# A change to a kernel

A Trainium2 kernel in raw Bass. Each change is traced through the code before it is run; then its result is given, and at the end why.

## The inputs

From the reference program:

~~~python
kernel_name = 'mk_gps_d1_gnn_r32_2ffeb4'
~~~

The reference program's inputs, by name, type and shape:

~~~text
x: float32 [512, 1024]
src: int32 [8192]
dst: int32 [8192]
L0_gnn_W_hh: float32 [2048, 1024]
L0_gnn_b_hh: float32 [1024]
L0_gnn_W_oo: float32 [2048, 1024]
L0_gnn_b_oo: float32 [1024]
L0_gnn_W_ho: float32 [2048, 1024]
L0_gnn_b_ho: float32 [1024]
L0_gnn_W_a: float32 [1024, 1]
L0_gnn_b_a: float32 [1]
L0_gnn_W_hn: float32 [2048, 1024]
L0_gnn_b_hn: float32 [1024]
L0_gnn_W_on: float32 [2048, 1024]
L0_gnn_b_on: float32 [1024]
L0_mix_w_qkv: float32 [1024, 3072]
L0_mix_b_qkv: float32 [3072]
L0_mix_w_proj: float32 [1024, 1024]
L0_mix_b_proj: float32 [1024]
L0_ffn_ln1_g: float32 [1024]
L0_ffn_ln1_b: float32 [1024]
L0_ffn_w1: float32 [128, 1024]
L0_ffn_b1: float32 [128]
L0_ffn_ln2_g: float32 [128]
L0_ffn_ln2_b: float32 [128]
L0_ffn_w2: float32 [1024, 128]
L0_ffn_b2: float32 [1024]
~~~

## The kernel

This version passes the check below. Parts that the changes do not touch are left out, as marked.

~~~python
import numpy as np
import concourse.bass as bass
from concourse import mybir
F32 = mybir.dt.float32
F32R = mybir.dt.float32r
BF16 = mybir.dt.bfloat16
FP16 = mybir.dt.float16
I32 = mybir.dt.int32
U32 = mybir.dt.uint32
ALU = mybir.AluOpType
ACT = mybir.ActivationFunctionType
AX = mybir.AxisListType
RMAX = bass.bass_isa.ReduceOp.max
RADD = bass.bass_isa.ReduceOp.add
P = 128
N = 512
D = 1024
# ... lines 18 to 20 left out
MT = N // P
KT = D // P
CW = 512
# ... lines 24 to 26 left out
E_HH, E_OO = 256, 1280
T_HO = (E - E_HH - E_OO) // P
T_OO = E_OO // P
T_RAW = T_HO + T_OO
NB = N // P
S_HO = T_HO + NB - 1
S_OO = T_OO + NB - 1
T_GATHERED = S_HO + S_OO
UT = T_GATHERED + E_HH // P
PLACE = 13
LN_EPS = 1e-5
ROUND = 12582912.0
# ... lines 39 to 51 stand in the diff
ROWS.update({c: [1, 2, 3] for c in (ON0, ON1, BON0, BON1)})
ROWS.update({c: [0, 1] for c in HH})
FIRST = {}
_n = 0
for _c in range(CHUNKS):
    FIRST[_c] = _n
# ... lines 58 to 64 left out
SLOTS = 5
LAG = 2
SECOND = 5
PACKED = 12
WORDS = (T_GATHERED + PACKED - 1) // PACKED
ADDED_HERE = list(range(T_GATHERED))
HEAD = 4
# ... lines 72 to 75 left out
       [("z", a, j) for a in range(2) for j in range(4)]
# ... lines 77 to 88 stand in the diff
    table_d = nc.dram_tensor("edge_tables", (2 * 2 * N, D), F32, kind="Internal").ap()
# ... lines 90 to 95 left out
        at = place[0]
# ... lines 97 to 99 left out
    def sb(name, shape, dt, at=None):
        size = int(np.prod(shape[1:])) * mybir.dt.size(dt)
        return nc.alloc_sbuf_tensor_at(name, shape, dt, offset=region(size) if at is None else at)
    xT_hi = sb("xT_hi", [P, KT, N], F32R)
    at_xT_lo = region(KT * N * 4)
    xT_lo = sb("xT_lo", [P, KT, N], F32R, at_xT_lo)
    A_raw = sb("A_raw", [P, NB, N], F32, at_xT_lo)
    raw = sb("w_raw", [P, 2, HALF], F32)
    at_w_hi = region(RING * HALF * 4)
    w_hi = sb("w_hi", [P, RING, HALF], F32R, at_w_hi)
# ... lines 110 to 121 left out
    xn_raw = sb("xn_raw", [P, MT, D], F32, at_b)
    top = sb("top", [P, MT, D], F32, at_b)
    q8 = [sb(f"q8_{m}", [P, D], BF16, at_b + 4096 * m) for m in range(MT)]
    q8T = [sb(f"q8T_{m}", [P, KT, P], BF16, at_b + 4096 * m + 2048) for m in range(MT)]
# ... lines 126 to 134 stand in the diff
    y2 = [sb(f"y2_{m}", [P, H], F32, at_stage + 1024 * m + 512) for m in range(MT)]
    at_big = region(32768 + 16384)
# ... lines 137 to 144 stand in the diff
    ho_values = sb("ho_values", [P, T_HO, 2, S_HO], FP16, at_big + 16384)
    oo_values = sb("oo_values", [P, T_OO, 2, S_OO], FP16, at_big + 16384 + 11456)
    xn_hi = [sb(f"xn_hi{k}", [P, MT, P], F32R, at_big + 4096 * k) for k in range(KT)]
    xn_lo = [sb(f"xn_lo{k}", [P, MT, P], F32R, at_big + 4096 * k + 2048) for k in range(KT)]
    x2 = sb("x2", [P, MT, D], F32, at_big)
    hbuf = sb("hbuf", [P, MT, D], F32, at_big + 16384)
    at_q = region(8192)
# ... lines 152 to 168 left out
    dst_sorted = sb("dst_sorted", [P, T_GATHERED], F32, at_q + 6400)
# ... lines 170 to 175 stand in the diff
    oT_hi = [sb(f"oT_hi{k}", [P, N], F32R, (at_b + 8192, at_big + 40960)[k // 4] + 2048 * (k % 4))
             for k in range(KT)]
    oT_lo = [sb(f"oT_lo{k}", [P, N], F32R, (at_q, at_b)[k // 4] + 2048 * (k % 4)) for k in range(KT)]
    at_kv = region(8192)
    feat_src_lo = sb("feat_src_lo", [P, KT, E_HH], F32R, at_kv)
# ... lines 181 to 187 stand in the diff
    b1_bc = sb("b1_bc", [P, H], F32, at_kv + 4096)
# ... lines 189 to 194 left out
    at_bhl = region(4096)
# ... lines 196 to 203 stand in the diff
    z0 = sb("z0", [P, KT, P], F32, at_bhl)
# ... lines 205 to 207 left out
    zeros = sb("zeros", [P, P], FP16)
# ... lines 209 to 212 left out
    src_f = sb("src_f", [P, UT], F32)
    dst_f = sb("dst_f", [P, UT], F32)
# ... lines 215 to 217 left out
    place_of = sb("place_of", [P, 1 + NB], F32)
    far_dst = sb("far_dst", [P, T_GATHERED], F32)
    dst_t = sb("dst_t", [P, P], FP16)
# ... lines 221 to 226 stand in the diff
    rden = sb("rden", [P, NB], F32)
    logit_hh = sb("logit_hh", [P, 2, 2], F32)
    logit = sb("logit", [P, UT], F32)
    mx_e = sb("max_of_edge", [P, UT], F32)
    ex = sb("ex", [P, UT], F32)
    ex16 = sb("ex16", [P, UT], FP16)
    ex_hi = sb("ex_hi", [P, UT], F32)
    ex_lo = sb("ex_lo", [P, UT], F32)
# ... lines 235 to 248 left out
    bank_high = nc.alloc_psum_tensor("bank_high", [P, NB, CW], F32)
    bank = [t[:, i, :] for t in (bank_low, bank_high) for i in range(NB)]
    def sem(name):
        return nc.alloc_semaphore(name)
# ... lines 253 to 268 left out
    w_lo_done = sem("w_lo_done")
    seeded = sem("seeded")
    prod_ready = sem("prod_ready")
    evac_done = sem("evac_done")
    stage_stored = [sem(f"stage_stored{s}") for s in range(2)]
# ... lines 274 to 290 left out
    row_added_here = sem("row_added_here")
    first_halves = sem("first_halves")
    edge_dot = sem("edge_dot")
# ... lines 294 to 306 left out
    oT_lo_done = sem("oT_lo_done")
    places_ready = sem("places_ready")
# ... lines 309 to 313 left out
    parts_ready = sem("parts_ready")
# ... lines 315 to 320 stand in the diff
    hot_dst_done = sem("hot_dst_done")
    hot_src_done = sem("hot_src_done")
    hot_done = sem("hot_done")
    hot_lo_done = sem("hot_lo_done")
# ... lines 325 to 330 stand in the diff
    z_psum = sem("z_psum")
# ... lines 332 to 334 left out
    bhn1_loaded = sem("bhn1_loaded")
# ... lines 336 to 343 stand in the diff
    bot_evac = sem("bot_evac")
# ... lines 345 to 358 left out
    dve_step = sem("dve_step")
# ... lines 360 to 377 left out
# ... lines 378 to 384 stand in the diff
        for i in range(len(ROWS[c])):
            if c in HH:
                bank_of[c, i] = (4 if c in (HHT0, HHB0) else 6) + i
            else:
                b = bank_of[c, i] = turn % 4
                turn += 1
# ... lines 391 to 398 stand in the diff
        for i in range(len(ROWS[c])):
            if c == HHT0:
                key = (T4, 2)
            elif c == HHT1 or bank_free[c, i][0] < c - 1:
# ... lines 403 to 409 stand in the diff
        return seed_order.index((c, i)) + 1
    def seeds_to(c):
        return sum(len(ROWS[b]) for b in BIASED if b < c)
    def stored_no(c):
        return sum(len(ROWS[b]) for b in STORED if b < c)
# ... lines 415 to 417 left out
    def _(sp):
        def load_x(m):
            sp.dma_start(x_in[:, m, :], x[m]).then_inc(x_loaded[m], 16)
        def load_half(c, h):
            sp.dma_start(raw[:, h, :], wt[WEIGHTS[c], :, h * HALF:(h + 1) * HALF]).then_inc(raw_loaded[h], 16)
# ... lines 423 to 436 stand in the diff
# ... lines 437 to 439 left out
        sp.dma_start(w1_raw[:, :], w1).then_inc(w12_loaded, 16)
# ... lines 441 to 444 left out
        for m in range(MT):
            sp.wait_ge(xn_ready, m + 1)
            sp.dma_start(xn_d[m], xn[:, m, :]).then_inc(xn_stored, 16)
        def load_next(c, h):
            sp.wait_ge(w_lo_done, 2 * (c - 1) + h + 1)
            load_half(c, h)
# ... lines 451 to 460 stand in the diff
                n = TABLES.index(c)
                for m in range(MT):
                    store(m % 2, table_tiles[2 * (n // 4) + 1 - n % 4 // 2, m, :, (n % 2) * CW:(n % 2 + 1) * CW], was_read(c, m))
            elif c in STORED:
                dram = mix_d if c in (PR0, PR1) else top_d
                col = 0 if c in (HN0, ON0, PR0) else CW
                for i, m in enumerate(ROWS[c]):
# ... lines 468 to 482 stand in the diff
        sp.dma_start(g1_bc[:, :], ln1_g.partition_broadcast(P)).then_inc(bc_loaded, 16)
        sp.dma_start(bb1_bc[:, :], ln1_b.partition_broadcast(P)).then_inc(bc_loaded, 16)
        sp.dma_start(b2_bc[:, :], b2.partition_broadcast(P)).then_inc(bc_loaded, 16)
# ... lines 486 to 491 stand in the diff
        for j, m in enumerate(ORDER):
            sp.wait_ge(o_done, 2 * (j + 1))
            sp.dma_start(out[m], hbuf[:, m, :]).then_inc(out_stored, 16)
        sp.wait_ge(out_stored, 16 * MT)
    @block.gpsimd
    def _(pool):
# ... lines 498 to 546 left out
        for t in range(T_GATHERED + LAG):
# ... lines 548 to 561 left out
            if u >= 0 and u not in ADDED_HERE:
                s = u % SLOTS
# ... lines 564 to 573 stand in the diff
# ... lines 574 to 582 left out
    def _(act):
# ... lines 584 to 593 left out
        def step(ins):
            steps[0] += 1
            ins.then_inc(act_step, 1)
            act.wait_ge(act_step, steps[0])
        def hi_half(c, h):
            if h == 0:
                act.wait_ge(prod_ready, FIRST[c - 1] + HEAD)
            elif c == BON1:
                act.wait_ge(prod_ready, FIRST[BON0] + HEAD)
            else:
                act.wait_ge(first_halves, c)
            act.wait_ge(raw_loaded[h], 16 * (c + 1))
            act.activation(w_half(c, h)[0], raw[:, h, :], ACT.Copy).then_inc(w_hi_done, 1)
# ... lines 607 to 617 left out
        def evac_stage(n, slot, free, b):
            act.wait_ge(prod_ready, n + 1 + HEAD)
            if not (isinstance(free, int) and free == 0):
                act.wait_ge(stage_stored[slot], free)
            act.activation(stage[:, slot, :], bank[b][:, :], ACT.Copy).then_inc(evac_done, 1)
        def seed(c, i):
            for nc_, ni in seeds.get((c, i), ()):
                act.wait_ge(bias_loaded, 16 * (BIASED.index(nc_) + 1))
                if nc_ in HH:
                    act.wait_ge(hh_open, 1)
                else:
                    act.wait_ge(*was_read(*bank_free[nc_, ni]))
                act.activation(bank[bank_of[nc_, ni]][:, :], bias_bc[:, :], ACT.Copy).then_inc(seeded, 1)
                if (nc_, ni) == seed_order[seeds_to(nc_ + 1) - 1] and nc_ != BIASED[-1]:
                    act.wait_ge(seeded, seeds_to(nc_ + 1))
                    load_bias(BIASED.index(nc_) + 1)
# ... lines 634 to 680 left out
        def exponents():
            act.wait_ge(ex_asked, 1)
            act.activation(ex[:, :], ex[:, :], ACT.Exp).then_inc(ex_done, 1)
        def hot_tiles(first, end):
# ... lines 685 to 698 stand in the diff
            if c == T4:
                split_feat(0)
# ... lines 701 to 707 stand in the diff
            if c == T4:
# ... lines 709 to 716 left out
            if c == K1:
# ... lines 718 to 732 stand in the diff
                    hot_tiles(*HOT_BEFORE[c, i])
# ... lines 734 to 738 left out
                elif c in (V0, V1):
                    act.wait_ge(prod_ready, n + 1 + HEAD)
                    act.activation(vbuf[:, m, :, 0:P], bank[bank_of[c, i]][:, :].rearrange("p (j e) -> p j e", j=4), ACT.Copy).then_inc(evac_done, 1)
                elif c in (Q0, Q1):
# ... lines 743 to 749 stand in the diff
                if (c, i) in ((HN0, 0), (ON0, 0), (ON0, 2)):
# ... lines 751 to 777 stand in the diff
# ... lines 778 to 797 left out
    def _(dve):
        steps = [0]
        asked = [0]
        def step(ins):
            steps[0] += 1
            ins.then_inc(dve_step, 1)
            dve.wait_ge(dve_step, steps[0])
# ... lines 805 to 834 left out
        def lo_half(c, h):
            hi, lo = w_half(c, h)
            dve.wait_ge(w_hi_done, 2 * c + h + 1)
            dve.tensor_tensor(lo, raw[:, h, :], f32(hi), ALU.subtract).then_inc(w_lo_done, 1)
# ... lines 839 to 863 left out
        def place_edges():
# ... lines 865 to 873 left out
            for b in range(NB):
                for k, cols in enumerate((slice(0, T_HO), slice(T_HO, T_RAW))):
                    last = dve.scalar_tensor_tensor(out=placed[:, b, cols], in0=counted[:, b, cols], scalar=seg_offset[:, 2 * b + k:2 * b + k + 1],
# ... lines 877 to 885 left out
        def spread(ap, n, w):
            return ap.unsqueeze(2).broadcast_to([P, n, w])
        def along(ap, n, w):
            return ap.unsqueeze(1).broadcast_to([P, n, w])
# ... lines 890 to 898 left out
        def read_places():
# ... lines 900 to 910 left out
            for k, (first, w) in enumerate(((0, S_HO), (S_HO, S_OO))):
                cols, at = slice(first, first + w), 2 * first
                dve.tensor_copy(src_f[:, cols], bank[6][:, at:at + w])
                dve.tensor_scalar(src_row[:, cols], bank[6][:, at:at + w], float(2 * k * N), None, ALU.add).then_inc(idx_ready, 1)
                step(dve.tensor_scalar(dst_sorted[:, cols], bank[6][:, at + w:at + 2 * w], 1.0, None, ALU.mult))
# ... lines 916 to 921 stand in the diff
            step(dve.tensor_tensor(digits, digits, along(weight4[:, :], WORDS, PACKED), ALU.mult))
# ... lines 923 to 974 left out
        def load_blocks():
            block_words.clear()
            for first in range(0, WORDS, 3):
                _, values = nc.values_load_multi_w_load_instructions(block_i[0:1, first:first + 3], engines=[mybir.EngineType.DVE],
                                                                     min_val=0, max_val=4 ** PACKED - 1)
                block_words.extend(values)
        def block_of(t):
            return (block_words[t // PACKED] >> (2 * (t % PACKED))) & (NB - 1)
# ... lines 983 to 1073 left out
        def reduce_maxima():
# ... lines 1075 to 1077 left out
            step(dve.tensor_tensor(rest[:, :], least[:, :], parts[:, :, 0], ALU.subtract))
# ... lines 1079 to 1102 stand in the diff
            step(dve.scalar_tensor_tensor(out=ex[:, :], in0=logit[:, :], scalar=ba_sb[:, 0:1], in1=mx_e[:, :], op0=ALU.add, op1=ALU.add))
            dve.tensor_scalar(ex[:, :], ex[:, :], 0.0, None, ALU.min).then_inc(ex_asked, 1)
            dve.wait_ge(ex_done, 1)
# ... lines 1106 to 1145 stand in the diff
# ... lines 1146 to 1155 left out
                    add_kq("q", 1, j)
# ... lines 1157 to 1167 stand in the diff
                hh_logits(0, 0)
# ... lines 1169 to 1180 left out
            if c == Q0:
# ... lines 1182 to 1213 stand in the diff
            for c in range(2):
                q = 2 * j + c
                cols = slice(c * CW, (c + 1) * CW)
# ... lines 1217 to 1223 stand in the diff
                ins = dve.bn_stats(stats[:, m, c, :], x2[:, m, cols])
# ... lines 1225 to 1319 left out
    def _(pe):
# ... lines 1321 to 1331 left out
        def split_product(dest, pairs, start, stop):
            last = None
            for i, (lh, ll, rh, rl) in enumerate(pairs):
                last_one = stop and i == len(pairs) - 1
                pe.matmul(dest, lh, rh, start=start and i == 0, stop=False, skip_group_check=True)
                pe.matmul(dest, lh, rl, start=False, stop=False, skip_group_check=True)
                last = pe.matmul(dest, ll, rh, start=False, stop=last_one, skip_group_check=True)
            return last
# ... lines 1340 to 1363 left out
        def chunk_product(c, lhs, before=None):
            for h in range(2):
                pe.wait_ge(w_lo_done, 2 * c + h + 1)
                for i, m in enumerate(ROWS[c]):
# ... lines 1368 to 1389 left out
# ... lines 1390 to 1398 stand in the diff
# ... lines 1399 to 1436 left out
        def transpose_maxima():
# ... lines 1438 to 1441 left out
            for b in range(NB):
                ins = pe.transpose(bank[4][:, b * P:(b + 1) * P], run[:, b * P:(b + 1) * P], ident[:, :])
            ins.then_inc(run_psum, 1)
        def load_blocks():
            _, words = nc.values_load_multi_w_load_instructions(block_i[0:1, :], engines=[mybir.EngineType.PE], min_val=0, max_val=4 ** PACKED - 1)
# ... lines 1447 to 1490 stand in the diff
            pe.wait_ge(wq_done, 2)
# ... lines 1492 to 1541 left out
        for c in range(BON0):
# ... lines 1543 to 1550 left out
# ... lines 1551 to 1580 stand in the diff
# ... lines 1581 to 1605 left out
        def bottom(j, c):
# ... lines 1607 to 1609 left out
            if ORDER[j] == 0:
# ... lines 1611 to 1619 left out
# ... lines 1620 to 1627 stand in the diff
# ... lines 1628 to 1703 left out
~~~

## The check

Each version is built for the chip and then run in the instruction-level simulator with its race detector on. The run must end, and the outputs must be finite and agree with the reference within bounds. A version can fail by a data race, a semaphore race, a deadlock, NaN or inf, wrong values, a read of memory that it has not written, or a refusal by the build. The simulator fills memory that was never written with NaN and refuses most reads of bytes that still belong to an earlier tile.

## Change 1, to the kernel above

~~~diff
--- before.py
+++ after.py
@@ -39,13 +39,13 @@
 FAR = 2.0 ** 110
 NONE = 3.0e38
 T0, T1, T2, T3, T4, HHT0, T5, HHB0, T6, HHT1, T7, HHB1 = range(12)
-(K0, V0, K1, V1, Q0, Q1, HN0, ON0, PR0, PR1, HN1, ON1, BON0, BON1, BHN0, BHN1) = range(12, 28)
+(K0, V0, K1, V1, Q0, Q1, HN0, ON0, PR0, PR1, ON1, HN1, BON0, BON1, BHN0, BHN1) = range(12, 28)
 CHUNKS = 28
 TABLES = [T0, T1, T2, T3, T4, T5, T6, T7]
-WEIGHTS = [2, 3, 0, 1, 6, 8, 7, 9, 4, 10, 5, 11, 12, 14, 16, 17, 18, 19, 13, 20, 22, 23, 15, 21, 24, 25, 26, 27]
+WEIGHTS = [2, 3, 0, 1, 6, 8, 7, 9, 4, 10, 5, 11, 12, 14, 16, 17, 18, 19, 13, 20, 22, 23, 21, 15, 24, 25, 26, 27]
 BIAS_ROW = {T2: 0, T3: 1, T6: 2, T7: 3, HHT0: 4, HHT1: 5, K0: 6, HN0: 7, V0: 8, HN1: 9, K1: 10, V1: 11, ON0: 12, ON1: 13, PR0: 14, PR1: 15}
 BIASED = sorted(BIAS_ROW)
-STORED = TABLES + [HN0, ON0, PR0, PR1, HN1, ON1]
+STORED = TABLES + [HN0, ON0, PR0, PR1, ON1, HN1]
 HH = (HHT0, HHB0, HHT1, HHB1)
 ROWS = {c: list(range(MT)) for c in range(CHUNKS)}
 ROWS.update({c: [0] for c in (HN0, HN1, BHN0, BHN1)})
@@ -77,12 +77,17 @@
 ATTEND = {(HN0, 1, 0): [(0, 0), (0, 1)], (ON0, 0, 0): [(0, 2), (0, 3)], (ON0, 1, 0): [(1, 0), (1, 1)], (ON0, 1, 2): [(1, 2), (1, 3)]}
 DEN8 = {(Q1, 1, 0): 0, (ON0, 0, 1): 1}
 KV_AT = {(K1, 0, 0): 0, (Q0, 0, 0): 1}
-MAX_AT, LOOKUP_AT = (PR1, 0, 3), (PR1, 1, 3)
-A_AT = {(ON1, 0, 1): (0, 3), (ON1, 0, 2): (3, 8), (ON1, 1, 0): (8, 13), (ON1, 1, 1): (13, 18), (ON1, 1, 2): (18, 24)}
-A_LATER = 24
-HOT_BEFORE = {(ON1, 0): (0, 8), (ON1, 1): (8, 13), (ON1, 2): (13, 18)}
+MAX_AT = (PR1, 1, 2)
+LOOKUP_AT = {(PR1, 1, 3): (0, 6), (ON1, 0, 0): (6, 12), (ON1, 0, 1): (12, 19)}
+A_AT = {(ON1, 1, 0): (0, 6), (ON1, 1, 1): (6, 12)}
+A_LATER = 12
+HOT_BEFORE = {(ON1, 0): (0, 8), (ON1, 1): (8, 12)}
 MASKS = 8
-HOT = 8
+HOT = 16
+SOURCES = 12
+HOT_T = 6
+WIDE = NB * 3
+HELD = CW // WIDE
 GROUP = 4
 def build(nc, x, src, dst, wt, bias_rows, bq, w_a, b_a, ln1_g, ln1_b, w1, b1, ln2_g, ln2_b, w2, b2, out):
     xn_d = nc.dram_tensor("xn_scratch", (MT, P, D), F32, kind="Internal").ap()
@@ -126,9 +131,7 @@
     at_edge = region(4096 + 2048)
     wa_bc = sb("wa_bc", [P, D], F32, at_edge)
     other = sb("other_node", [P, MASKS, P], BF16, at_edge + 4096)
-    hot_src = sb("hot_src", [P, 4, N], FP16, at_edge)
     hot_dst = sb("hot_dst", [P, 2, GROUP * P], FP16, at_edge + 4096)
-    hot_T = sb("hot_T", [P, 2, N], BF16, at_edge + 4096)
     at_stage = region(4096)
     stage = sb("stage", [P, 2, CW], F32, at_stage)
     y1 = [sb(f"y1_{m}", [P, H], F32, at_stage + 1024 * m) for m in range(MT)]
@@ -137,8 +140,12 @@
     x_in = sb("x_in", [P, MT, D], F32, at_big)
     xn = sb("xn", [P, MT, D], F32, at_big + 16384)
     rows = sb("gathered_rows", [P, SLOTS, D], F32, at_big)
-    dst_bc = sb("dst_bc", [P, UT * P], FP16, at_big)
     dst_rows = sb("gathered_dst", [P, SECOND, D], F32, at_big + SLOTS * 4096)
+    dst_bc = sb("dst_bc", [P, UT * P], FP16, at_big + SLOTS * 4096)
+    hot_T = sb("hot_T", [P, HOT_T, N], BF16, at_big + 8192)
+    in_tile = sb("block_in_tile", [P, T_GATHERED, NB], F32, at_big)
+    sums = sb("block_sums", [P, T_GATHERED, NB], F32, at_big + 2048)
+    hot_src = [sb(f"hot_src{i}", [P, N], FP16, at_edge + 1024 * i if i < 4 else at_big + 40960 + 1024 * (i - 4)) for i in range(SOURCES)]
     last_hi = sb("last_w_hi", [P, HALF], F32R, at_big + 32768)
     last_lo = sb("last_w_lo", [P, HALF], F32R, at_big + 40960)
     hot_place = sb("hot_place", [P, T_RAW, P], FP16, at_big)
@@ -170,6 +177,8 @@
     block_f = sb("block_f", [P, WORDS * PACKED], F32, at_q + 6688)
     src_raw = sb("src_raw", [P, ET], F32, at_q + 6976)
     dst_raw = sb("dst_raw", [P, ET], F32, at_q + 7232)
+    hot_hi = sb("hot_hi", [P, HOT, P], FP16, at_q)
+    hot_lo = sb("hot_lo", [P, HOT, P], FP16, at_q + 4096)
     AT_hi = sb("AT_hi", [P, MT, N], F32R, at_q)
     g1_bc = sb("g1_bc", [P, D], F32, at_q)
     bb1_bc = sb("bb1_bc", [P, D], F32, at_q + 4096)
@@ -181,7 +190,6 @@
     tmp = sb("tmp", [P, 2, N], F32, at_kv)
     before16 = sb("before16", [P, P], FP16, at_kv)
     ones16 = sb("ones16", [P, P], FP16, at_kv + 256)
-    x_part = sb("x_part", [P, MT, CW], F32, at_kv)
     kvb = sb("kvb", [P, KT, P], F32, at_kv + 4096)
     AT_lo = sb("AT_lo", [P, MT, N], F32R, at_kv)
     b2_bc = sb("b2_bc", [P, D], F32, at_kv)
@@ -196,8 +204,6 @@
     bias_bc = sb("bias_bc", [P, CW], F32, at_bhl)
     at_run = region(4096)
     run = sb("running_min", [P, N], F32, at_run)
-    hot_hi = sb("hot_hi", [P, HOT, P], FP16, at_run)
-    hot_lo = sb("hot_lo", [P, HOT, P], FP16, at_run + 2048)
     iota = sb("iota", [P, N], FP16)
     ks8 = sb("ks8", [P, KT * 8], F32)
     rz = sb("rz", [P, N], F32, at_run + 2048)[64:72, :]
@@ -221,6 +227,8 @@
     least = sb("least", [P, NB], F32)
     rest = sb("rest", [P, NB], F32)
     parts = sb("parts", [P, NB, 3], BF16)
+    block_16 = sb("block_of_tile", [P, T_GATHERED], FP16)
+    node_row = sb("node_row", [P, NB], I32)
     block_w = sb("block_w", [P, WORDS], F32)
     block_i = sb("block_i", [P, WORDS], I32)
     den = sb("den", [P, NB], F32)
@@ -315,6 +323,7 @@
     hot_T_done = sem("hot_T_done")
     hot_T_used = sem("hot_T_used")
     mx_read = sem("mx_read")
+    marked = sem("marked")
     hh_open = sem("hh_open")
     ex_asked = sem("ex_asked")
     ex_done = sem("ex_done")
@@ -325,6 +334,7 @@
     hot_used = sem("hot_used")
     A_psum = sem("A_psum")
     A_copied = sem("A_copied")
+    A_copied_here = sem("A_copied_here")
     AT_psum = sem("AT_psum")
     A_hi_done = sem("A_hi_done")
     A_lo_done = sem("A_lo_done")
@@ -336,8 +346,7 @@
     xnr_loaded = sem("xnr_loaded")
     xn_hi_done = sem("xn_hi_done")
     xn_lo_done = sem("xn_lo_done")
-    x_part_loaded = sem("x_part_loaded")
-    x_added = sem("x_added")
+    x_summed = [sem(f"x_summed{m}") for m in range(MT)]
     mix_loaded = [sem(f"mix_loaded{m}") for m in range(MT)]
     top_loaded = sem("top_loaded")
     bc_loaded = sem("bc_loaded")
@@ -378,7 +387,7 @@
     def use_of(kind, a, j):
         return USES.index((kind, a, j))
     def evac_no(c, i):
-        return FIRST[c] + i + 1 - sum(len(ROWS[b]) for b in HH + (PR0, PR1) if b < c)
+        return FIRST[c] + i + 1 - sum(len(ROWS[b]) for b in HH if b < c)
     bank_of, bank_free, owner = {}, {}, {}
     turn = 0
     for c in range(BON0):
@@ -391,8 +400,6 @@
                 bank_free[c, i] = owner.get(b)
                 owner[b] = (c, i)
     def was_read(c, i):
-        if c in (PR0, PR1):
-            return x_added, MT * (c == PR1) + i + 1
         return evac_done, evac_no(c, i) + HEAD
     seeds = {}
     for c in BIASED:
@@ -403,7 +410,7 @@
                 key = (c - 1, -1)
             else:
                 pc, pi = bank_free[c, i]
-                key = (c - 1, len(ROWS[pc]) if pc in (PR0, PR1) else pi)
+                key = (c - 1, pi)
             seeds.setdefault(key, []).append((c, i))
     seed_order = [row for key in sorted(seeds) for row in seeds[key]]
     def seed_no(c, i):
@@ -423,14 +430,6 @@
         def store(slot, dram, ready):
             sp.wait_ge(*ready)
             sp.dma_start(dram, stage[:, slot, :]).then_inc(stage_stored[slot], 16)
-        def load_x_part(c):
-            col = 0 if c == PR0 else CW
-            if c == PR0:
-                sp.wait_ge(oT_lo_done, KT)
-            else:
-                sp.wait_ge(x_added, MT)
-            for m in range(MT):
-                sp.dma_start(x_part[:, m, :], x[m, :, col:col + CW]).then_inc(x_part_loaded, 16)
         load_x(0)
         load_half(0, 0)
         load_x(1)
@@ -451,10 +450,8 @@
         for c in range(BON0):
             if c < ON1:
                 load_next(c + 2, 0)
-            if c in (PR0, PR1):
-                load_x_part(c)
-            if c == HN1:
-                sp.wait_ge(prod_ready, FIRST[HN1] + HEAD)
+            if c == ON1:
+                sp.wait_ge(prod_ready, FIRST[ON1] + HEAD)
                 for m in range(MT):
                     sp.dma_start(xn_raw[:, m, :], xn_d[m]).then_inc(xnr_loaded, 16)
             if c in TABLES:
@@ -468,15 +465,18 @@
                     store((stored_no(c) + i) % 2, dram[m, :, col:col + CW], was_read(c, i))
             if c < ON1:
                 load_next(c + 2, 1)
-        for c in (BON1, BHN0):
-            for h in range(2):
-                load_next(c, h)
+            if c == ON1:
+                load_next(BON0, 0)
+                load_next(BON0, 1)
         for s in range(2):
-            sp.wait_ge(stage_stored[s], 16 * (stored_no(ON1 + 1) // 2))
+            sp.wait_ge(stage_stored[s], 16 * (stored_no(HN1 + 1) // 2))
         sp.wait_ge(xn_lo_done, KT)
         for m in range(MT):
             sp.dma_start(top[:, m, :], top_d[m]).then_inc(top_loaded, 16)
+        load_next(BON1, 0)
         for m in range(MT):
+            if m == 2:
+                load_next(BON1, 1)
             sp.wait_ge(z_psum, m + 1)
             sp.dma_start(x2[:, m, :], mix_d[m]).then_inc(mix_loaded[m], 16)
         sp.wait_ge(z_psum, KT)
@@ -486,6 +486,8 @@
         sp.dma_start(b1_bc[:, :], b1.partition_broadcast(P)).then_inc(bc_loaded, 16)
         sp.dma_start(g2_bc[:, :], ln2_g.partition_broadcast(P)).then_inc(bc_loaded, 16)
         sp.dma_start(bb2_bc[:, :], ln2_b.partition_broadcast(P)).then_inc(bc_loaded, 16)
+        for h in range(2):
+            load_next(BHN0, h)
         for h in range(2):
             sp.wait_ge(prod_ready, FIRST[BON0] + 5 + HEAD)
             sp.dma_start(bhn1[:, h, :], wt[BHN1, :, h * HALF:(h + 1) * HALF]).then_inc(bhn1_loaded, 16)
@@ -564,10 +566,16 @@
                 pool.wait_ge(src_landed[s], 16 * (u // SLOTS + 1))
                 gather(u, rows[:, s, :], dst_row, dst_landed[s], ALU.add)
         pool.wait_ge(dst_stored, 16)
-        pool.wait_ge(edge_dot, T_GATHERED)
+        pool.wait_ge(row_added_here, T_GATHERED)
         flat = dst_d.rearrange("t e -> (t e)")
         for i, (a, b) in enumerate(((0, 24), (24, 48), (48, UT))):
             pool.dma_start(dst_bc[:, a * P:b * P], flat[a * P:b * P].partition_broadcast(P)).then_inc(dst_loaded[i], 16)
+        for m in range(MT):
+            pool.wait_ge(mix_loaded[m], 16)
+            pool.indirect_dma_start(
+                x2[:, m, :], None, x.rearrange("m p d -> (m p) d"),
+                bass.IndirectOffsetOnAxis(ap=node_row[:, m:m + 1].bitcast(U32), axis=0), compute_op=ALU.add,
+            ).then_inc(x_summed[m], 16)
         def power(n):
             pool.wait_ge(rstd_asked, n + MT + 1)
             m, which = POWERS[n]
@@ -685,14 +693,16 @@
             for t in range(first, end):
                 if t < T_GATHERED:
                     at, s, w = hot_dst[:, t // GROUP % 2, t % GROUP * P:(t % GROUP + 1) * P], t % HOT, 1
+                    if t == 0:
+                        act.wait_ge(prod_ready, FIRST[ON1] + HEAD)
                     if t % GROUP == 0:
                         act.wait_ge(hot_dst_done, t // GROUP + 1)
                     if t >= HOT:
                         act.wait_ge(hot_used, t + 1 - HOT)
                 else:
-                    at, s, w = hot_dst[:, t % 2, :], NB * (t % 2), NB
+                    at, s, w = hot_dst[:, t - T_GATHERED, :], NB * (1 + t - T_GATHERED), NB
                     act.wait_ge(hot_dst_done, T_GATHERED // GROUP + t - T_GATHERED + 1)
-                    act.wait_ge(hot_used, t - 1 if t == T_GATHERED + 1 else T_GATHERED)
+                    act.wait_ge(hot_used, T_GATHERED - HOT + NB * (2 + t - T_GATHERED))
                 hi = hot_hi[:, s:s + w, :].rearrange("p w n -> p (w n)")
                 act.activation(hi, at, ACT.Copy, scale=ex_hi[:, t:t + 1]).then_inc(hot_done, 1)
         for c in range(BON0):
@@ -701,7 +711,7 @@
             if c == ON0:
                 for j in range(2, 4):
                     attend(0, j)
-            if c != ON1:
+            if c < ON1:
                 hi_half(c + 1, 0)
             if c == T0:
                 transposed_hi(3)
@@ -718,15 +728,18 @@
                 copy_kv(0)
             if c == Q0:
                 copy_kv(1)
-            if c != ON1:
+            if c < ON1:
                 hi_half(c + 1, 1)
             if c >= T4:
                 masks(c + 1, 1)
             if c == T4:
                 split_feat(1)
-            if c == PR1:
+            if c == HN1:
+                break
+            seed(c, -1)
+            if c == ON1:
+                hi_half(HN1, 0)
                 exponents()
-            seed(c, -1)
             for i, m in enumerate(ROWS[c]):
                 n = FIRST[c] + i
                 if (c, i) in HOT_BEFORE:
@@ -743,7 +756,7 @@
                     a = int(c == Q1)
                     pair = 4 * a + i
                     positive_part(c, i, use_of("q", a, i), qT[a][:, i, :], neg=nbq[:, pair:pair + 1], pos=bq_sb[:, pair:pair + 1])
-                elif c in STORED and c not in (PR0, PR1):
+                elif c in STORED:
                     s = stored_no(c) + i
                     evac_stage(n, s % 2, 16 * (s // 2), bank_of[c, i])
                 seed(c, i)
@@ -751,27 +764,30 @@
                     a, j = int(c == ON0), 2 * int((c, i) == (ON0, 2))
                     attend(a, j)
                     attend(a, j + 1)
-            if c in (PR0, PR1):
-                seed(c, len(ROWS[c]))
-        hot_tiles(A_AT[ON1, 1, 2][0], UT)
-        act.wait_ge(xnr_loaded, 16 * MT)
         act.wait_ge(hot_T_used, T_GATHERED // GROUP + 2)
-        for k in range(KT):
-            act.activation(xn_hi[k][:, :, :], xn_raw[:, :, k * P:(k + 1) * P], ACT.Copy).then_inc(xn_hi_done, 1)
+        for t in range(HOT_BEFORE[ON1, 1][1], UT):
+            hot_tiles(t, t + 1)
+            if t == HOT_BEFORE[ON1, 1][1] + 11:
+                hi_half(HN1, 1)
+                act.wait_ge(xnr_loaded, 16 * MT)
+            if t >= UT - 4 * KT and (t - UT) % 4 == 0:
+                k = KT + (t - UT) // 4
+                act.activation(xn_hi[k][:, :, :], xn_raw[:, :, k * P:(k + 1) * P], ACT.Copy).then_inc(xn_hi_done, 1)
         hi_half(BON0, 0)
-        hi_half(BON0, 1)
         act.wait_ge(A_psum, 1)
-        for b in range(NB):
+        for b in range(0, NB, 2):
             act.activation(A_raw[:, b, :], bank[4 + b][:, :], ACT.Copy, accum_out=den[:, b:b + 1]).then_inc(A_copied, 1)
-        hi_half(BON1, 0)
-        hi_half(BON1, 1)
+        evac_stage(FIRST[HN1], stored_no(HN1) % 2, 16 * (stored_no(HN1) // 2), bank_of[HN1, 0])
         for s in range(MT):
             act.wait_ge(AT_psum, s + 1)
             act.activation(AT_hi[:, s, :], bank[s][:, :], ACT.Copy).then_inc(A_hi_done, 1)
+        hi_half(BON0, 1)
         for k in range(KT):
             act.wait_ge(z_psum, k + 1)
             act.activation(xT_hi[:, k, :], bank[4 + k % 4][:, :], ACT.Copy).then_inc(z_hi_done, 1)
             act.activation(z0[:, k, :], bank[4 + k % 4][:, 0:P], ACT.Copy).then_inc(z0_done, 1)
+            if k in (4, 6):
+                hi_half(BON1, int(k == 6))
         def copy_qT(j):
             act.wait_ge(qT_psum, j + 1)
             act.activation(q8T[ORDER[j]][:, :, :].rearrange("p k h -> p (k h)"), bank[4][:, :].bitcast(BF16), ACT.Copy).then_inc(qT_done, 1)
@@ -916,6 +932,9 @@
                 dve.tensor_scalar(dst_row[:, cols], dst_sorted[:, cols], 1.0, float((2 * k + 1) * N - 1), ALU.max, ALU.add).then_inc(idx_ready, 1)
             dve.scalar_tensor_tensor(out=dst_f[:, 0:T_GATHERED], in0=block_f[:, 0:T_GATHERED], scalar=-float(P), in1=dst_sorted[:, :],
                                      op0=ALU.mult, op1=ALU.add).then_inc(idx_ready, 1)
+            step(dve.tensor_copy(block_16[:, :], block_f[:, 0:T_GATHERED]))
+            dve.wait_ge(places_ready, 2)
+            dve.tensor_copy(node_row[:, :], place_of[:, 1:1 + NB])
             digits = block_f[:, :].rearrange("p (w i) -> p w i", i=PACKED)
             dve.wait_ge(idx_ready, 5)
             dve.tensor_scalar(far_dst[:, :], dst_f[:, 0:T_GATHERED], -FAR, None, ALU.mult).then_inc(idx_ready, 1)
@@ -1079,24 +1098,35 @@
             step(dve.tensor_copy(parts[:, :, 1], rest[:, :]))
             step(dve.tensor_tensor(rest[:, :], rest[:, :], parts[:, :, 1], ALU.subtract))
             dve.tensor_copy(parts[:, :, 2], rest[:, :]).then_inc(parts_ready, 1)
-        def look_up():
-            dve.wait_ge(places_ready, 2)
+        def look_up(first, end):
             groups = T_GATHERED // GROUP
-            for g in range(groups + 2):
+            for g in range(first, end):
                 if g * GROUP in (0, 24, 48):
                     dve.wait_ge(dst_loaded[g * GROUP // 24], 16)
-                if g >= 2:
-                    dve.wait_ge(hot_T_used, g - 1)
+                if g >= HOT_T:
+                    dve.wait_ge(hot_T_used, g - HOT_T + 1)
                 if g < groups:
-                    dve.tensor_scalar(hot_T[:, g % 2, :], dst_bc[:, g * N:(g + 1) * N], place_of[:, 0:1], None, ALU.is_equal).then_inc(hot_T_done, 1)
+                    dve.tensor_scalar(hot_T[:, g % HOT_T, :], dst_bc[:, g * N:(g + 1) * N], place_of[:, 0:1], None, ALU.is_equal).then_inc(hot_T_done, 1)
                 else:
                     for half in range(2):
                         b = 2 * (g - groups) + half
-                        ins = dve.tensor_scalar(hot_T[:, g % 2, half * E_HH:(half + 1) * E_HH], dst_bc[:, T_GATHERED * P:UT * P],
+                        ins = dve.tensor_scalar(hot_T[:, g % HOT_T, half * E_HH:(half + 1) * E_HH], dst_bc[:, T_GATHERED * P:UT * P],
                                                 place_of[:, 1 + b:2 + b], None, ALU.is_equal)
                     ins.then_inc(hot_T_done, 1)
+        def mark_blocks():
+            dve.tensor_tensor(in_tile[:, :, :], along(iota[:, 0:NB], T_GATHERED, NB), spread(block_16[:, :], T_GATHERED, NB), ALU.is_equal).then_inc(marked, 1)
+        def read_maxima():
+            groups = T_GATHERED // GROUP
+            dve.wait_ge(marked, 1)
+            for n, (first, end) in enumerate(((0, HELD), (HELD, T_GATHERED))):
+                dve.wait_ge(hot_T_used, end // GROUP + 1 if n == 0 else groups)
+                ins = dve.tensor_reduce(sums[:, first:end, :], bank[5 + n][:, 0:(end - first) * WIDE].rearrange("p (t b i) -> p t b i", b=NB, i=3), AX.X, ALU.add)
+            step(ins)
+            step(dve.tensor_tensor(sums[:, :, :], sums[:, :, :], in_tile[:, :, :], ALU.mult))
+            dve.tensor_reduce(mx_e[:, 0:T_GATHERED], sums[:, :, :], AX.X, ALU.add)
             dve.wait_ge(hot_T_used, groups + 2)
-            dve.tensor_reduce(mx_e[:, :], bank[5][:, 0:3 * UT].rearrange("p (t i) -> p t i", i=3), AX.X, ALU.add).then_inc(mx_read, 1)
+            col = (T_GATHERED - HELD) * WIDE
+            dve.tensor_reduce(mx_e[:, T_GATHERED:UT], bank[6][:, col:col + 6].rearrange("p (t i) -> p t i", i=3), AX.X, ALU.add).then_inc(mx_read, 1)
             dve.wait_ge(mx_read, 1)
         def exponents():
             step(dve.tensor_scalar(mx_e[:, :], mx_e[:, :], ba_sb[:, 0:1], None, ALU.subtract))
@@ -1106,40 +1136,41 @@
             step(dve.tensor_copy(ex16[:, :], ex[:, :]))
             step(dve.tensor_copy(ex_hi[:, :], ex16[:, :]))
             step(dve.tensor_tensor(ex_lo[:, :], ex[:, :], ex_hi[:, :], ALU.subtract))
-        def hot_group(g):
+        def hot_targets(g):
             first = g * GROUP
             if g >= 2:
                 dve.wait_ge(hot_done, GROUP * (g - 1))
-                dve.wait_ge(hot_used, GROUP * (g - 1))
+                dve.wait_ge(hot_lo_done, g - 1)
             dve.tensor_tensor(hot_dst[:, g % 2, :].rearrange("p (t n) -> p t n", n=P), along(one_up, GROUP, P),
                               spread(dst_f[:, first:first + GROUP], GROUP, P), ALU.is_equal).then_inc(hot_dst_done, 1)
+        def hot_remainders(g):
+            first = g * GROUP
             dve.wait_ge(hot_dst_done, g + 1)
+            if g == 0:
+                dve.wait_ge(prod_ready, FIRST[ON1] + HEAD)
+            if first >= HOT:
+                dve.wait_ge(hot_used, first + GROUP - HOT)
             dve.tensor_tensor(hot_lo[:, first % HOT:first % HOT + GROUP, :], hot_dst[:, g % 2, :].rearrange("p (t n) -> p t n", n=P),
                               spread(ex_lo[:, first:first + GROUP], GROUP, P), ALU.mult).then_inc(hot_lo_done, 1)
-            for t in range(first, first + GROUP):
-                hot_source(t)
         def hot_source(t):
-            if t >= 4:
-                dve.wait_ge(hot_used, t - 3)
-            dve.tensor_scalar(hot_src[:, t % 4, :], iota[:, :], src_f[:, t:t + 1], None, ALU.is_equal).then_inc(hot_src_done, 1)
+            if t == 4:
+                dve.wait_ge(prod_ready, FIRST[ON1] + HEAD)
+            if t >= SOURCES:
+                dve.wait_ge(hot_used, t + 1 - SOURCES)
+            dve.tensor_scalar(hot_src[t % SOURCES][:, :], iota[:, :], src_f[:, t:t + 1], None, ALU.is_equal).then_inc(hot_src_done, 1)
         def hot_hh():
             for t in range(T_GATHERED, UT):
-                dve.wait_ge(hot_done, T_GATHERED if t == T_GATHERED else T_GATHERED - GROUP)
-                dve.wait_ge(hot_lo_done, T_GATHERED // GROUP + t - T_GATHERED)
-                dve.tensor_scalar(hot_dst[:, t % 2, :], iota[:, :], dst_f[:, t:t + 1], None, ALU.is_equal).then_inc(hot_dst_done, 1)
-                dve.wait_ge(hot_used, T_GATHERED)
-                dve.tensor_scalar(hot_lo[:, NB * (t % 2):NB * (t % 2) + NB, :].rearrange("p w n -> p (w n)"), iota[:, :], dst_f[:, t:t + 1],
+                u = t - T_GATHERED
+                dve.wait_ge(hot_done, T_GATHERED - GROUP * (1 - u))
+                dve.wait_ge(hot_lo_done, T_GATHERED // GROUP - 1 + u)
+                dve.tensor_scalar(hot_dst[:, u, :], iota[:, :], dst_f[:, t:t + 1], None, ALU.is_equal).then_inc(hot_dst_done, 1)
+                dve.wait_ge(hot_used, T_GATHERED - HOT + 2 * NB + NB * u)
+                s = NB * (1 + u)
+                dve.tensor_scalar(hot_lo[:, s:s + NB, :].rearrange("p w n -> p (w n)"), iota[:, :], dst_f[:, t:t + 1],
                                   ex_lo[:, t:t + 1], ALU.is_equal, ALU.mult).then_inc(hot_lo_done, 1)
                 hot_source(t)
-        def add_x(c, i):
-            s, b = stored_no(c) + i, bank_of[c, i]
-            dve.wait_ge(prod_ready, FIRST[c] + i + 1 + HEAD)
-            dve.wait_ge(x_part_loaded, 16 * MT * (1 + int(c == PR1)))
-            dve.wait_ge(stage_stored[s % 2], 16 * (s // 2))
-            dve.tensor_tensor(stage[:, s % 2, :], bank[b][:, :], x_part[:, i, :], ALU.add).then_inc(x_added, 1)
-        for c in range(T4, ON1 + 1):
-            if c != HN1:
-                lo_half(c, 1)
+        for c in range(T4, ON1):
+            lo_half(c, 1)
             if c == ON0:
                 for j in range(4):
                     attend(0, j)
@@ -1157,11 +1188,7 @@
             if c == PR0:
                 for j in range(4):
                     attend(1, j)
-            if c in (PR1, HN1):
-                for i in range(MT):
-                    add_x(PR0 if c == PR1 else PR1, i)
-            if c != ON1:
-                lo_half(c + 1, 0)
+            lo_half(c + 1, 0)
             if c == T4:
                 split_feat(1)
             if c == T7:
@@ -1182,32 +1209,50 @@
                 spread_ks(1)
             if c == PR1:
                 catch_up()
+                lo_half(ON1, 1)
+                mark_blocks()
                 reduce_maxima()
-                lo_half(HN1, 1)
-                look_up()
+                look_up(0, 19)
+                for t in range(GROUP):
+                    hot_source(t)
+                hot_targets(0)
+                hot_targets(1)
+                read_maxima()
                 exponents()
-            if c == HN1:
-                hot_group(0)
-        for g in range(1, T_GATHERED // GROUP):
-            hot_group(g)
+        for g in range(T_GATHERED // GROUP):
+            if g >= 2:
+                hot_targets(g)
+            hot_remainders(g)
+            if g >= 1:
+                for t in range(g * GROUP, (g + 1) * GROUP):
+                    hot_source(t)
+            if g in (10, 13):
+                lo_half(HN1, int(g == 13))
         hot_hh()
         for k in range(KT):
             dve.wait_ge(xn_hi_done, k + 1)
             dve.tensor_tensor(xn_lo[k][:, :, :], xn_raw[:, :, k * P:(k + 1) * P], f32(xn_hi[k][:, :, :]), ALU.subtract).then_inc(xn_lo_done, 1)
-        lo_half(BON0, 0)
-        lo_half(BON0, 1)
+        dve.wait_ge(A_psum, 1)
+        for b in range(1, NB, 2):
+            dve.tensor_copy(A_raw[:, b, :], bank[4 + b][:, :]).then_inc(A_copied_here, 1)
         for s in range(MT):
             dve.wait_ge(A_hi_done, s + 1)
             dve.tensor_tensor(AT_lo[:, s, :], bank[s][:, :], f32(AT_hi[:, s, :]), ALU.subtract).then_inc(A_lo_done, 1)
-        dve.wait_ge(A_copied, NB)
+        dve.wait_ge(A_copied, NB // 2)
+        dve.wait_ge(A_copied_here, NB // 2)
+        for b in range(1, NB, 2):
+            ins = dve.tensor_reduce(den[:, b:b + 1], A_raw[:, b, :], AX.X, ALU.add)
+        step(ins)
         step(dve.tensor_scalar(rden[:, :], den[:, :], 1e-30, None, ALU.max))
         step(dve.reciprocal(rden[:, :], rden[:, :]))
         for k in range(KT):
             dve.wait_ge(z_hi_done, k + 1)
             dve.wait_ge(z0_done, k + 1)
             dve.tensor_tensor(xT_lo[:, k, :], bank[4 + k % 4][:, :], f32(xT_hi[:, k, :]), ALU.subtract).then_inc(z_lo_done, 1)
-            if k in (1, 4):
-                lo_half(BON1, int(k == 4))
+            if k in (0, 2):
+                lo_half(BON0, int(k == 2))
+            if k in (5, 7):
+                lo_half(BON1, int(k == 7))
         dve.wait_ge(top_loaded, 16 * MT)
         def finish_rows(j):
             m = ORDER[j]
@@ -1217,7 +1262,7 @@
                 dve.wait_ge(prod_ready, FIRST[BON0] + q + 1 + HEAD)
                 dve.scalar_tensor_tensor(out=top[:, m, cols], in0=bank[q % 3][:, :], scalar=rden[:, m:m + 1], in1=top[:, m, cols],
                                          op0=ALU.mult, op1=ALU.add).then_inc(bot_evac, 1)
-                dve.wait_ge(mix_loaded[m], 16)
+                dve.wait_ge(x_summed[m], 16)
                 dve.wait_ge(bot_evac, q + 1)
                 step(dve.scalar_tensor_tensor(out=x2[:, m, cols], in0=top[:, m, cols], scalar=0.0, in1=x2[:, m, cols],
                                               op0=ALU.max, op1=ALU.add))
@@ -1390,9 +1435,10 @@
                     if (c, h, i) == (K0, 1, 0):
                         transpose_dst()
                     if (c, h, i) == MAX_AT:
+                        matrix_words.extend(load_blocks())
                         transpose_maxima()
-                    if (c, h, i) == LOOKUP_AT:
-                        look_up()
+                    if (c, h, i) in LOOKUP_AT:
+                        look_up(*LOOKUP_AT[c, h, i])
                     if (c, h, i) in A_AT:
                         matrix_tiles(*A_AT[c, h, i])
         def transpose_feat(side):
@@ -1447,44 +1493,45 @@
             return words
         def block_of(words, t):
             return (words[t // PACKED] >> (2 * (t % PACKED))) & (NB - 1)
-        def look_up():
-            words = load_blocks()
-            pe.wait_ge(parts_ready, 1)
+        def look_up(first, end):
             groups = T_GATHERED // GROUP
-            for g in range(groups):
+            if first == 0:
+                pe.wait_ge(parts_ready, 1)
+            for g in range(first, min(end, groups)):
                 pe.wait_ge(hot_T_done, g + 1)
                 for t in range(g * GROUP, (g + 1) * GROUP):
-                    at = hot_T[:, g % 2, t % GROUP * P:(t % GROUP + 1) * P]
-                    last = pe.matmul(bank[5][:, 3 * t:3 * t + 3], at, parts[:, bass.ds(block_of(words, t), 1), :].rearrange("p b i -> p (b i)"),
+                    at = hot_T[:, g % HOT_T, t % GROUP * P:(t % GROUP + 1) * P]
+                    col = t % HELD * WIDE
+                    last = pe.matmul(bank[5 + t // HELD][:, col:col + WIDE], at, parts[:, :, :].rearrange("p b i -> p (b i)"),
                                      start=True, stop=True, skip_group_check=True)
                 last.then_inc(hot_T_used, 1)
-            pe.wait_ge(hot_T_done, groups + 2)
-            for u in range(2):
-                t = T_GATHERED + u
-                for b in range(NB):
-                    at = hot_T[:, (groups + b // 2) % 2, b % 2 * E_HH + u * P:b % 2 * E_HH + (u + 1) * P]
-                    last = pe.matmul(bank[5][:, 3 * t:3 * t + 3], at, parts[:, b, :], start=b == 0, stop=b == NB - 1, skip_group_check=True)
-                last.then_inc(hot_T_used, 1)
+            if end > groups:
+                pe.wait_ge(hot_T_done, groups + 2)
+                for u in range(2):
+                    col = (T_GATHERED - HELD) * WIDE + 3 * u
+                    for b in range(NB):
+                        at = hot_T[:, (groups + b // 2) % HOT_T, b % 2 * E_HH + u * P:b % 2 * E_HH + (u + 1) * P]
+                        last = pe.matmul(bank[6][:, col:col + 3], at, parts[:, b, :], start=b == 0, stop=b == NB - 1, skip_group_check=True)
+                    last.then_inc(hot_T_used, 1)
         matrix_words = []
         def matrix_tiles(first, end):
             if first == 0:
                 pe.wait_ge(mx_read, 1)
                 for b in range(NB):
                     pe.matmul(bank[4 + b][:, :], zeros[:, :], iota[:, :], start=True, stop=True)
-                matrix_words.extend(load_blocks())
             for t in range(first, end):
                 pe.wait_ge(hot_src_done, t + 1)
                 pe.wait_ge(hot_done, t + 1)
                 pe.wait_ge(hot_lo_done, t // GROUP + 1 if t < T_GATHERED else T_GATHERED // GROUP + t - T_GATHERED + 1)
                 if t < T_GATHERED:
                     out = bank_high[:, bass.ds(block_of(matrix_words, t), 1), :].rearrange("p b n -> p (b n)")
-                    pe.matmul(out, hot_hi[:, t % HOT, :], hot_src[:, t % 4, :], start=False, stop=True, skip_group_check=True)
-                    pe.matmul(out, hot_lo[:, t % HOT, :], hot_src[:, t % 4, :], start=False, stop=True, skip_group_check=True).then_inc(hot_used, 1)
+                    pe.matmul(out, hot_hi[:, t % HOT, :], hot_src[t % SOURCES][:, :], start=False, stop=True, skip_group_check=True)
+                    pe.matmul(out, hot_lo[:, t % HOT, :], hot_src[t % SOURCES][:, :], start=False, stop=True, skip_group_check=True).then_inc(hot_used, 1)
                 else:
                     for b in range(NB):
-                        s = NB * (t % 2) + b
-                        pe.matmul(bank[4 + b], hot_hi[:, s, :], hot_src[:, t % 4, :], start=False, stop=True, skip_group_check=True)
-                        last = pe.matmul(bank[4 + b], hot_lo[:, s, :], hot_src[:, t % 4, :], start=False, stop=True, skip_group_check=True)
+                        s = NB * (1 + t - T_GATHERED) + b
+                        pe.matmul(bank[4 + b], hot_hi[:, s, :], hot_src[t % SOURCES][:, :], start=False, stop=True, skip_group_check=True)
+                        last = pe.matmul(bank[4 + b], hot_lo[:, s, :], hot_src[t % SOURCES][:, :], start=False, stop=True, skip_group_check=True)
                     last.then_inc(hot_used, 1)
         def transpose_mlp_weights():
             pe.wait_ge(hh_read, 2)
@@ -1551,30 +1598,34 @@
             if c == HHB0:
                 pe.wait_ge(feat_lo_done, 8)
             lhs = {PR0: oT, PR1: oT, HHT0: feat_src, HHT1: feat_src, HHB0: feat_dst, HHB1: feat_dst}.get(c, xT)
+            if c == HN1:
+                matrix_tiles(A_LATER, UT)
+                pe.matmul(bank[7][:, :], zeros[:, :], iota[:, :], start=False, stop=True, skip_group_check=True).then_inc(A_psum, 1)
             if c == T0:
                 first_chunk()
             else:
                 chunk_product(c, lhs, (lambda k: pe.wait_ge(oT_lo_done, k + 1)) if c == PR0 else None)
             if c == HHB1:
                 transpose_mlp_weights()
-        matrix_tiles(A_LATER, UT)
-        pe.matmul(bank[7][:, :], zeros[:, :], iota[:, :], start=False, stop=True, skip_group_check=True).then_inc(A_psum, 1)
         pe.wait_ge(evac_done, evac_no(ON1, 2) + HEAD)
-        pe.wait_ge(evac_done, evac_no(HN1, 0) + HEAD)
-        for b in range(NB):
-            pe.wait_ge(A_copied, b + 1)
-            for s in range(MT):
+        pe.wait_ge(A_copied, NB // 2)
+        pe.wait_ge(A_copied_here, NB // 2)
+        for s in range(MT):
+            if s == bank_of[HN1, 0]:
+                pe.wait_ge(evac_done, evac_no(HN1, 0) + HEAD)
+            for b in range(NB):
                 last = pe.transpose(bank[s][:, b * P:(b + 1) * P], A_raw[:, b, s * P:(s + 1) * P], ident[:, :])
-                if b == NB - 1:
-                    last.then_inc(AT_psum, 1)
-        pe.wait_ge(A_lo_done, MT)
+            last.then_inc(AT_psum, 1)
         for k in range(KT):
             if k >= 4:
                 pe.wait_ge(z_lo_done, k - 3)
                 pe.wait_ge(z0_done, k - 3)
             pe.wait_ge(xn_lo_done, k + 1)
-            pairs = [(xn_hi[k][:, s, :], xn_lo[k][:, s, :], AT_hi[:, s, :], AT_lo[:, s, :]) for s in range(MT)]
-            split_product(bank[4 + k % 4][:, :], pairs, True, True).then_inc(z_psum, 1)
+            for s in range(MT):
+                pe.wait_ge(A_lo_done, s + 1)
+                pair = (xn_hi[k][:, s, :], xn_lo[k][:, s, :], AT_hi[:, s, :], AT_lo[:, s, :])
+                last = split_product(bank[4 + k % 4][:, :], [pair], s == 0, s == MT - 1)
+            last.then_inc(z_psum, 1)
         def up(j):
             m = ORDER[j]
             pe.wait_ge(q_ready, j + 1)
@@ -1620,8 +1671,8 @@
                 last.then_inc(prod_ready, 1)
                 return
             chunk = (BON0, BON1)[c]
-            pe.wait_ge(w_lo_done, 2 * (chunk + 1))
             for h in range(2):
+                pe.wait_ge(w_lo_done, 2 * chunk + h + 1)
                 last = half_product(q % 3, chunk, h, ORDER[j], xT, h == 0, h == 1,
                                     (lambda k: pe.wait_ge(z_lo_done, k + 1)) if q == 0 else None)
             last.then_inc(prod_ready, 1)
~~~

### Trace

1. The diff, in order.
 - Chunk order: HN1 and ON1 swap (ON1=22, HN1=23); WEIGHTS and STORED swap with them.
 - LOOKUP_AT, A_AT, HOT_BEFORE respread; HOT 8→16, SOURCES 12, HOT_T 6, WIDE, HELD.
 - Buffers: hot_src list, hot_T, dst_bc, in_tile, sums, hot_hi/hot_lo at at_q, block_16, node_row; x_part goes.
 - Semaphores: marked, A_copied_here, x_summed come; x_part_loaded, x_added go.
 - evac_no, was_read and seed keys treat PR0/PR1 like other stored chunks.
 - SP: no x_part loads; BON0, BON1, BHN0 loads moved.
 - Pool: indirect accumulate of x into x2.
 - ACT: hot_tiles waits, exponents moved to ON1, A_raw copies halved, HN1 evacuated late.
 - DVE: look_up in ranges, mark_blocks, read_maxima, hot_group split into hot_targets, hot_remainders, hot_source, A_raw odd copies.
 - PE: look_up over all blocks into banks 5 and 6, matrix tiles before HN1, transposes and z reordered.

2. Constants. `look_up(0, 19)` must equal groups+2, so groups=17, T_GATHERED=68, UT=70. Check: S_OO=10+3=13, S_HO=55, T_HO=52; ho_values takes 52*2*55*2=11440 bytes, inside its 11456. WIDE=12, HELD=42.

3. Chunk swap. Index 22 gets weight 21 (ON1), 23 gets 15 (HN1); BIAS_ROW is keyed by name. Banks by turn: ON0 1-3, PR0 0-3, PR1 0-3, ON1 0-2, HN1 3. HN1's previous owner is (PR1,3), chunk 21 < 22, so its key is (ON1,-1), seeded before ON1's rows. ON1's rows key on (PR1,0..2), after their evacuation. Consistent.

4. Stage slots. stored_no(HN1)=32+1+3+4+4+3=47, slot 1, wait 16*23; 23 odd entries precede it. The final SP wait is 16*24 on each slot, and 24 entries lie in each. evac_no subtracts only HH rows, and PR rows now go through `evac_stage`, which increments evac_done. Closes.

5. Weight ring: can SP, ACT and DVE block in a circle? SP at c=21 loads HN1 halves after lo(ON1,0) and lo(ON1,1); DVE makes lo(ON1,1) before reduce_maxima. At c=22 SP waits for lo(HN1,0), made by DVE at g=10, from ACT's `hi_half(HN1, 0)`, issued before exponents. hi(HN1,1) follows hot tile 23; DVE asks for it at g=13. Group 13's targets need `hot_done` 48, so ACT is already past tile 23 then. No cycle.

6. Look-up. t=41 writes bank 5 columns 492:504; t=42 goes to bank 6 column 0; t=67 ends at 312; the HH columns are 312:318. hot_T's ring of 6: group 6 waits hot_T_used 1. read_maxima reads bank 5 after hot_T_used 42//4+1=11, that is through tile 43, and bank 6 after 17. PE's HH matmuls at columns 312+ are then writing bank 6 while DVE may reduce columns 0:312 of it. Does anything order these? DVE waits only `groups` = 17 for n=1, while PE, inside the same `look_up(12, 19)`, waits only `hot_T_done` 19, already given, and goes on into bank 6. The Trainium skill's PSUM page says a TensorE write and a VectorE read of one bank and quadrant at once collide, disjoint columns included. Eight three-column matmuls against a bank 5 reduce of 504 values: if DVE is already past the bank 5 reduce when 17 arrives, it starts on bank 6 during them. This overlap is possible, unordered, and a PSUM bank conflict.

7. Block buffers. in_tile is 68*4*4=1088 bytes at at_big, sums 1088 at +2048, hot_T 8192..14336, dst_bc 20480..38400, hot_src 4..11 at 40960..49152, the region's end. hot_src 4 and up overlay oT_hi[4..7], and `if t == 4` waits for PR1's products. hot_hi/hot_lo at at_q overlay oT_lo[0..3]; ACT waits prod_ready at t=0 and DVE at g=0. Closed by those waits.

8. Hot tile pipeline. Old order on DVE: exponents, then hot_group, whose `hot_dst_done` increment followed the write of ex_hi. New order:
 `hot_targets(0)`, `hot_targets(1)`, `read_maxima()`, `exponents()`.
 So hot_dst_done reaches 2 before exponents starts. ACT runs `exponents()` (wait ex_asked 1, Exp, inc ex_done), then evaluates `hot_tiles(0, 8)` for (ON1,0). For t=0 it waits prod_ready FIRST[ON1]+HEAD and hot_dst_done 1; for t=4, hot_dst_done 2. Then `act.activation(hi, at, ACT.Copy, scale=ex_hi[:, t:t + 1])`.

9. Who writes ex_hi? DVE, after `dve.wait_ge(ex_done, 1)`: `step(dve.tensor_copy(ex16...))`, `step(dve.tensor_copy(ex_hi[:, :], ex16[:, :]))`. Question: does any wait on ACT follow that write for t=0..7? The steps raise dve_step, which only DVE waits on there. prod_ready comes from PR1's products, which need nothing of ex. hot_dst_done 1 and 2 precede read_maxima. hot_used applies from t=16. hot_lo_done, which does follow ex_lo, is waited on by PE, not ACT. Nothing orders the read. Only from t=8 on does hot_dst_done 3 come after exponents, since hot_targets(2) follows it.

10. Timing of step 9. ACT itself raises ex_done and then has only satisfied waits before the activation, while DVE has first ex16, a step, then ex_hi. ACT therefore tends to read ex_hi at about, or before, its write. The two engines are independent, so the pair is unordered on every schedule. Reading bytes still unwritten is one appearance of the same fault; the unordered pair is its cause.

11. Remaining places. Sources ring: t=12 waits hot_used 1. HH tiles: slots 4..7 and 8..11 of 16; ACT waits hot_used 68-16+8=60, meaning tiles through 59 are done, whose slots include 52..55 → 4..7; for the second, 64 covers slots 8..11. Correct. Pool's accumulate waits mix_loaded[m]; DVE waits x_summed[m]. PE waits A_copied 2 and A_copied_here 2 before transposes.

12. Weighing. The unordered read of ex_hi by ACT for tiles 0..7 stands on every schedule; the bank 6 overlap of step 6 is an additional possible fault of the same class. The race detector should report an unordered access first; a read of unwritten `ex_hi` is the next likeliest form. Forecast: data race.

Verdict before the run: it fails with a data race (chance of passing: 5 in 100).

### Result

The version failed with a data race.

~~~text
PsumBankConflict: PSUM bank conflict (core 0): PE WRITE(bank_high) and the earlier DVE READ(bank_high) both use PSUM bank 6, partitions 0-31, and nothing orders them: the earlier instruction is DVE instruction #511 and engine PE is only synchronized with DVE instructions through #503.
Prior Instruction I-4062 : DVE TensorReduce wait:S[hot_T_used]>=17 out=[dt.float32@block_sums_94_set+168:[[272, 128], [1, 104]]] in=[dt.float32@bank_high_set+1024:[[2048, 128], [3, 104], [1, 3]]] op=AluOpType.add axis=AxisListType.X  update:S[dve_step]++1
Current Instruction I-7064 :  PE Matmult wait:S[hot_T_done]>=19 out=[dt.float32@bank_high_set+1336:[[2048, 128], [1, 3]]] in=[dt.bfloat16@parts_215_set:[[12, 128], [1, 3]], dt.bfloat16@hot_T_92_set+2560:[[3072, 128], [1, 128]]] start_tensor_calc=True stop_tensor_calc=False tile_size=(128, 128) tile_position=(0, 0) 
~~~

## Trying a fix

Step 6 found it: I-4062 waits `hot_T_used` 17 and reads bank 6; I-7064, at byte 1336, needs only `hot_T_done` 19. The read needs `groups + 2`. Ordering is likewise missing for `ex_hi` (step 9), `hot_dst` slot 0 under group 16, and likely `A_raw` over `xT_lo`.

~~~diff
--- before.py
+++ after.py
@@ -696,4 +696,5 @@
                     if t == 0:
                         act.wait_ge(prod_ready, FIRST[ON1] + HEAD)
+                        act.wait_ge(ex_asked, 2)
                     if t % GROUP == 0:
                         act.wait_ge(hot_dst_done, t // GROUP + 1)
@@ -701,5 +702,5 @@
                         act.wait_ge(hot_used, t + 1 - HOT)
                 else:
-                    at, s, w = hot_dst[:, t - T_GATHERED, :], NB * (1 + t - T_GATHERED), NB
+                    at, s, w = hot_dst[:, 1 - (t - T_GATHERED), :], NB * (1 + t - T_GATHERED), NB
                     act.wait_ge(hot_dst_done, T_GATHERED // GROUP + t - T_GATHERED + 1)
                     act.wait_ge(hot_used, T_GATHERED - HOT + NB * (2 + t - T_GATHERED))
@@ -776,4 +777,5 @@
         hi_half(BON0, 0)
         act.wait_ge(A_psum, 1)
+        act.wait_ge(prod_ready, FIRST[HN1] + 1 + HEAD)
         for b in range(0, NB, 2):
             act.activation(A_raw[:, b, :], bank[4 + b][:, :], ACT.Copy, accum_out=den[:, b:b + 1]).then_inc(A_copied, 1)
@@ -1120,5 +1122,5 @@
             dve.wait_ge(marked, 1)
             for n, (first, end) in enumerate(((0, HELD), (HELD, T_GATHERED))):
-                dve.wait_ge(hot_T_used, end // GROUP + 1 if n == 0 else groups)
+                dve.wait_ge(hot_T_used, end // GROUP + 1 if n == 0 else groups + 2)
                 ins = dve.tensor_reduce(sums[:, first:end, :], bank[5 + n][:, 0:(end - first) * WIDE].rearrange("p (t b i) -> p t b i", b=NB, i=3), AX.X, ALU.add)
             step(ins)
@@ -1135,5 +1137,6 @@
             dve.wait_ge(ex_done, 1)
             step(dve.tensor_copy(ex16[:, :], ex[:, :]))
-            step(dve.tensor_copy(ex_hi[:, :], ex16[:, :]))
+            dve.tensor_copy(ex_hi[:, :], ex16[:, :]).then_inc(ex_asked, 1)
+            dve.wait_ge(ex_asked, 2)
             step(dve.tensor_tensor(ex_lo[:, :], ex[:, :], ex_hi[:, :], ALU.subtract))
         def hot_targets(g):
@@ -1164,5 +1167,5 @@
                 dve.wait_ge(hot_done, T_GATHERED - GROUP * (1 - u))
                 dve.wait_ge(hot_lo_done, T_GATHERED // GROUP - 1 + u)
-                dve.tensor_scalar(hot_dst[:, u, :], iota[:, :], dst_f[:, t:t + 1], None, ALU.is_equal).then_inc(hot_dst_done, 1)
+                dve.tensor_scalar(hot_dst[:, 1 - u, :], iota[:, :], dst_f[:, t:t + 1], None, ALU.is_equal).then_inc(hot_dst_done, 1)
                 dve.wait_ge(hot_used, T_GATHERED - HOT + 2 * NB + NB * u)
                 s = NB * (1 + u)
@@ -1234,4 +1237,5 @@
             dve.tensor_tensor(xn_lo[k][:, :, :], xn_raw[:, :, k * P:(k + 1) * P], f32(xn_hi[k][:, :, :]), ALU.subtract).then_inc(xn_lo_done, 1)
         dve.wait_ge(A_psum, 1)
+        dve.wait_ge(prod_ready, FIRST[HN1] + 1 + HEAD)
         for b in range(1, NB, 2):
             dve.tensor_copy(A_raw[:, b, :], bank[4 + b][:, :]).then_inc(A_copied_here, 1)
~~~

PE reaches `hot_T_used` 19 without DVE, so the bank 6 wait adds no cycle. ACT's `ex_asked` 2 follows the `ex_hi` write. Swapped slots fit the waits: slot 1 is free after `hot_done` 64, slot 0 after 68. The HN1 product needs neither copy of `A_raw`, so waiting for it cannot block. Left-out lines, such as `w_half` and the last weights' buffers, may hide another overlap among the many moved buffers; a pass is somewhat likelier than not. Chance of passing: 66 in 100.

The patched version passed the check.

The run confirms that the patched version passes; it was not run on a chip. The patch cures the bank 6 fault and gives up the overlap of that reduce with the HH matmuls, which a bank that nothing else uses at that time would keep. "At byte 1336" is false: the message counts float32 elements, and 1336 is 1024, the start of bank 6 in `bank_high`, plus column 312. "PE reaches `hot_T_used` 19 without DVE" is false: DVE raises `hot_T_done` to 19 first, before `read_maxima`. The other hunks were not tested alone; the `A_raw` waits rest on left-out lines.

## Why change 1 failed

The rule that decides the case goes by bank and quadrant, not by address: the Trainium skill's PSUM page has a TensorE write and a VectorE read collide there even at disjoint columns. Before the change, one reduce of bank 5 after `groups + 2` kept them apart.

A chip would be harmed whenever the two overlap: the page measures PSUM_COLLISION and wrong data. How often they overlap here is not run.

The trace in hindsight. The forecast before the run, a data race, was right. Step 6 holds the reported pair, but step 12 demoted it to "an additional possible fault"; its ranking of `ex_hi` first is false.

Steps 8 to 10 stand in the code, though no run reported that pair. In the patched version the second increment of `ex_asked`, on the write of `ex_hi`, orders it.

Step 11's "Correct" on the HH tiles holds for the slots of `hot_hi`; it misses `hot_dst`. Group 16 (tiles 64 to 67) uses slot 16 % 2 = 0, and `hot_hh` wrote the first HH tile into slot 0 after `hot_done` 64, when ACT could still be reading that group. The patched version uses slot 1 and then 0 on both ACT and DVE, which fits the waits on 64 and 68.

To carry over. When one reduce is split into early partial reads of PSUM, check for each read that every other matmul into that bank and a quadrant that the read touches, at any column, waits for the read or is finished before it. Otherwise move the matmul to another bank. A semaphore from writer to reader does not hold back the writer's next matmul.
